# A change to a kernel

A Trainium2 kernel in Tile for eight cores. Each change is traced through the code before it is run; then its result is given, and at the end why.

## The inputs

From the reference program:

~~~python
kernel_name = 'mk_recurrent_d1_jaxref_r8_8102f9'
~~~

The reference program's inputs, by name, type and shape, before any split over the cores:

~~~text
L0_attn_x: bfloat16 [8, 1024, 128]
L0_attn_W_qk: bfloat16 [128, 1024]
L0_attn_b_qk: bfloat16 [1024]
L0_attn_W_v: bfloat16 [128, 512]
L0_attn_b_v: bfloat16 [512]
L0_attn_W_out: bfloat16 [512, 128]
L0_attn_b_out: bfloat16 [128]
L0_attn_ln_gamma: bfloat16 [128]
L0_attn_ln_beta: bfloat16 [128]
L0_ffn_Wg: bfloat16 [8, 128]
L0_ffn_W1: bfloat16 [8, 256, 128]
L0_ffn_b1: bfloat16 [8, 256]
L0_ffn_W2: bfloat16 [8, 256, 128]
L0_ffn_b2: bfloat16 [8, 256]
L0_ffn_W3: bfloat16 [8, 128, 256]
L0_ffn_b3: bfloat16 [8, 128]
~~~

## The kernel

This version passes the check below. Parts that the changes do not touch are left out, as marked.

~~~python
from concourse import mybir
import concourse.bass as bass
BF = mybir.dt.bfloat16
F32 = mybir.dt.float32
U32 = mybir.dt.uint32
I32 = mybir.dt.int32
AF = mybir.ActivationFunctionType
ALU = mybir.AluOpType
AX = mybir.AxisListType
P = 128
NT = 8
H = 8
NE = 8
CAP = 384
NSLOT = NE * CAP
EPS = 1e-5
SHIFT = 40.0
RS2 = 2 ** -0.5
BURST = 25
# ... lines 20 to 27 stand in the diff
    x = ins["L0_attn_x"]
    V, A, G, T, SP = nc.vector, nc.scalar, nc.gpsimd, nc.tensor, nc.sync
    with tc.sbuf_pool(name="c", bufs=1) as c, tc.sbuf_pool(name="w", bufs=2) as w, \
            tc.tile_pool(name="dr", bufs=1, space=bass.MemoryType.DRAM) as dr, \
            tc.psum_pool(name="ps_s", bufs=2) as ps_s, tc.psum_pool(name="ps_o", bufs=1) as ps_o, \
            tc.psum_pool(name="ps_m", bufs=2) as ps_m:
        y_t = {}
        def mt(shape, dt, name):
# ... lines 36 to 41 stand in the diff
        SP.dma_start(out=x_sb[:, 4:8, :], in_=xv[:, 4:8, :])
        wqk = c.tile([P, 1024], BF, name="wqk")
        SP.dma_start(out=wqk[:], in_=ins["L0_attn_W_qk"][:, :])
        wg_n = c.tile([NE, P], BF, name="wg_n")
        SP.dma_start(out=wg_n[:], in_=ins["L0_ffn_Wg"][:, :])
        bqk = c.tile([4, 256], BF, name="bqk")
        SP.dma_start(out=bqk[:], in_=ins["L0_attn_b_qk"][:].rearrange("(c f) -> c f", c=4))
        wv = c.tile([P, 512], BF, name="wv")
        SP.dma_start(out=wv[:], in_=ins["L0_attn_W_v"][:, :])
        A.preload_act_table(AF.Sqrt)
        ident = c.tile([P, P], BF, name="ident")
        G.memset(ident[:], 0.0)
        G.affine_select(out=ident[:], in_=ident[:], pattern=[[-1, P]], compare_op=ALU.not_equal,
                        fill=1.0, base=0, channel_multiplier=1)
        zer = c.tile([P, 3 * P], BF, name="zer")
        V.memset(zer[:], 0.0)
        epst = c.tile([P, 1], F32, name="epst")
        V.memset(epst[:], EPS)
        xg_d = dr.tile([NSLOT, P], BF, name="xg_d")
        eo_d = dr.tile([NSLOT, P], BF, name="eo_d")
        SP.dma_start(out=xg_d[:, :].rearrange("(p a r) h -> p a (r h)", p=P, a=8),
                     in_=zer[:].unsqueeze(1).to_broadcast([P, 8, 3 * P]))
        w1T = c.tile([P, 1, 2048], BF, name="w1T")
        w2T = c.tile([P, 1, 2048], BF, name="w2T")
        w3T = c.tile([P, 2, 1024], BF, name="w3T")
        SP.dma_start_transpose(out=w1T[:], in_=ins["L0_ffn_W1"][:, :, :].rearrange("e f h -> (e f) h"))
        SP.dma_start_transpose(out=w2T[:], in_=ins["L0_ffn_W2"][:, :, :].rearrange("e f h -> (e f) h"))
        b1n = c.tile([NE, 256], BF, name="b1n")
        SP.dma_start(out=b1n[:], in_=ins["L0_ffn_b1"][:, :])
        b2n = c.tile([NE, 256], BF, name="b2n")
        SP.dma_start(out=b2n[:], in_=ins["L0_ffn_b2"][:, :])
        wo = c.tile([P, 4, P], BF, name="wo")
        SP.dma_start(out=wo[:], in_=ins["L0_attn_W_out"][:, :].rearrange("(c p) h -> p c h", p=P))
        SP.dma_start_transpose(out=w3T[:], in_=ins["L0_ffn_W3"][:, :, :].rearrange("e h f -> (e h) f"))
        bvn = c.tile([4, P], BF, name="bvn")
        SP.dma_start(out=bvn[:], in_=ins["L0_attn_b_v"][:].rearrange("(c f) -> c f", c=4))
        bo = c.tile([1, P], BF, name="bo")
        SP.dma_start(out=bo[:], in_=ins["L0_attn_b_out"][:].rearrange("(o h) -> o h", o=1))
        bet = c.tile([P, P], BF, name="bet")
        SP.dma_start(out=bet[:], in_=ins["L0_attn_ln_beta"][:].rearrange("(o h) -> o h", o=1).broadcast_to([P, P]))
        b3b = c.tile([P, NE * P], BF, name="b3b")
        SP.dma_start(out=b3b[:], in_=ins["L0_ffn_b3"][:, :].rearrange("(o e) h -> o (e h)", o=1).broadcast_to([P, NE * P]))
        gam = c.tile([P, P], BF, name="gam")
        SP.dma_start(out=gam[:], in_=ins["L0_attn_ln_gamma"][:].rearrange("(o h) -> o h", o=1).broadcast_to([P, P]))
        iotaE = c.tile([P, 2, NT, NE], U32, name="iotaE")
        G.iota(iotaE[:], pattern=[[0, 2 * NT], [1, NE]], base=0, channel_multiplier=0)
        eC = c.tile([P, NT, NE], F32, name="eC")
        G.iota(eC[:], pattern=[[0, NT], [CAP, NE]], base=0, channel_multiplier=0, allow_small_or_imprecise_dtypes=True)
        onesP = c.tile([P, P], BF, name="onesP")
        G.memset(onesP[:], 1.0)
        lst = c.tile([P, P], BF, name="lst")
        G.affine_select(out=lst[:], in_=onesP[:], pattern=[[1, P]], compare_op=ALU.is_gt,
                        fill=0.0, base=0, channel_multiplier=-1)
# ... lines 95 to 104 left out
        xn = c.tile([P, NT, P], BF, name="xn")
        xnT = c.tile([P, NT * P], BF, name="xnT")
        xT = c.tile([P, NT * P], BF, name="xT")
        def stats(pr):
            V.bn_stats(out=st[:, 2 * pr:2 * pr + 2, :].rearrange("p a b -> p (a b)"),
                       in_=x_sb[:, 2 * pr:2 * pr + 2, :].rearrange("p t d -> p d t"))
        sd = c.tile([P, NT], F32, name="sd")
        def sdev(hf):
            sl = slice(4 * hf, 4 * hf + 4)
            A.activation(out=sd[:, sl], in_=st[:, sl, 2], func=AF.Sqrt, bias=epst[:], scale=1.0 / P)
        def recip(hf):
            sl = slice(4 * hf, 4 * hf + 4)
            V.reciprocal(out=rstd[:, sl], in_=sd[:, sl])
        units_on = []
        def warm(n, cols=384):
            ps = mt([P, 1, 512], F32, "wm") if units_on else ps_s.tile([P, 2, 512], F32, name="s", tag="s")
            for _ in range(n):
                T.matmul(ps[:, 0, 0:cols], zer[:, 0:P], zer[:, 0:cols], start=True, stop=True)
        def norm_x(eng, t):
            eng.tensor_scalar(out=xn[:, t, :], in0=x_sb[:, t, :], scalar1=st[:, t, 1:2], scalar2=rstd[:, t:t + 1],
                              op0=ALU.subtract, op1=ALU.mult)
        lag = []
        hold = [False]
# ... lines 128 to 132 left out
        def flush():
            while lag:
                lag.pop(0)()
        def trans(dst, srcs, name, evict):
            n = len(srcs)
            tp = mt([P, 512], BF, name)
# ... lines 139 to 141 left out
        qT = [c.tile([P, 1024], BF, name=f"qT{i}") for i in range(4)]
        kT = [c.tile([P, 1024], BF, name=f"kT{i}") for i in range(4)]
        vA = c.tile([P, NT, H, 65], BF, name="vA")
        wqk_v = wqk[:].rearrange("p (c f j) -> p c f j", c=4, j=2)
        bqf = c.tile([P, 2, 4], F32, name="bqf")
        def proj(i, j, hf, eng="v"):
            ps = mt([P, 512], F32, "pj")
            T.matmul(ps[:], wqk_v[:, i, :, j], xnT[:, hf * 512:(hf + 1) * 512], start=True, stop=True)
            dst = (qT if j == 0 else kT)[i][:, hf * 512:(hf + 1) * 512]
            evict_later(lambda: V.tensor_scalar(out=dst, in0=ps[:], scalar1=bqf[:, j, i:i + 1], scalar2=None, op0=ALU.add))
        def proj_v(t):
            ps = mt([P, 512], F32, "pv_")
            T.matmul(ps[:], xnT[:, t * P:(t + 1) * P], wv[:], start=True, stop=True)
            evict_later(lambda: V.tensor_copy(out=vA[:, t, :, 0:64], in_=ps[:].rearrange("p (h d) -> p h d", h=H)))
        units = []
        blks = []
        for (i, t0, nt) in [(0, 0, 4), (0, 4, 4), (1, 0, 4), (1, 4, 4), (2, 0, 4), (3, 0, 4), (2, 4, 4),
                            (3, 4, 2), (3, 6, 2)]:
# ... lines 160 to 164 left out
        NU = len(units)
        s_tiles, p_tiles = {}, {}
        emitted = set()
        def S(u):
            emitted.add(u)
            i, t0, nt, kts, b, _ = units[u]
            Q = nt * P
            s = ps_s.tile([P, 2, 512], F32, name="s", tag="s")
            for k, kt in enumerate(kts):
                for a in range(2):
                    T.matmul(s[:, a, k * Q:(k + 1) * Q], kT[i][a * 64:(a + 1) * 64, kt * P:(kt + 1) * P],
                             qT[i][a * 64:(a + 1) * 64, t0 * P:(t0 + nt) * P], start=True, stop=True)
            s_tiles[u] = s
        def E(u):
            pt = w.tile([P, 2, 512], BF, name="pt", tag="pt", bufs=14)
            A.activation(out=pt[:], in_=s_tiles.pop(u)[:], func=AF.Exp, scale=0.125, bias=-SHIFT)
            p_tiles[u] = pt
        o_tiles = {}
        oT = [c.tile([P, 1024], BF, name=f"oT{i}") for i in range(4)]
        rcall = c.tile([P, 2, 4, NT], F32, name="rcall")
        def PV(u):
# ... lines 186 to 194 left out
            pt = p_tiles.pop(u)
# ... lines 196 to 202 left out
        def onorm(b):
            i, t0, nt, _, _ = blks[b]
            o = o_tiles.pop(b)
            if nt <= 2:
                ov = o[:, 0, 0:2 * nt * 65].rearrange("p (a j d) -> p a j d", a=2, j=nt)
            else:
                ov = o[:, :, 0:nt * 65].rearrange("p a (j d) -> p a j d", j=nt)
            on = w.tile([P, nt, 2, 64], BF, name="on", tag="on")
            rc = rcall[:, :, i, t0:t0 + nt]
            V.reciprocal(out=rc, in_=ov[:, :, :, 64])
            V.tensor_tensor(out=on[:].rearrange("p j a d -> p a j d"), in0=ov[:, :, :, 0:64],
                            in1=rc.unsqueeze(3).to_broadcast([P, 2, nt, 64]), op=ALU.mult)
            on_t[b] = on
        def otrans(b):
            i, t0, nt, _, _ = blks[b]
            on = on_t.pop(b)
            trans(oT[i][:, t0 * P:(t0 + nt) * P], [on[:, j, :, :].rearrange("p a d -> p (a d)") for j in range(nt)], "tpo", "v")
        wgT = c.tile([P, 2 * NE], BF, name="wgT")
        slot = c.tile([P, 2, NT], U32, name="slot")
        w12 = c.tile([P, 2, NT], F32, name="w12")
        gt = {}
        def g_wg(part):
            if part == 0:
                gt["sm"] = c.tile([NE, 1], F32, name="wgs")
                V.tensor_reduce(out=gt["sm"][:], in_=wg_n[:], op=ALU.add, axis=AX.X)
            elif part == 1:
                gt["nm"] = c.tile([NE, 1], F32, name="wgm")
# ... lines 230 to 236 left out
        def biasT():
            tp = mt([P, 512], BF, "tpg")
            bv = bqk[:].rearrange("c (f j) -> c f j", j=2)
            for j in range(2):
                T.transpose(tp[:, 4 * j:4 * j + 4], bv[:, :, j], ident[0:4, 0:4])
            V.tensor_copy(out=bqf[:], in_=tp[:, 0:8].rearrange("p (j c) -> p j c", j=2))
        def g_wgT():
            tp = mt([P, 512], BF, "tpg")
            for j in range(2):
                T.transpose(tp[:, 8 * j:8 + 8 * j], gt["hl"][:, j, :], ident[0:8, 0:8])
            V.tensor_copy(out=wgT[:], in_=tp[:, 0:16])
        def g_logits():
# ... lines 249 to 255 left out
        def g_top():
            m8 = c.tile([P, NT, 8], F32, name="m8")
            for t in range(NT):
                V.max(out=m8[:, t, :], in_=gt["lg"][:, t, :])
            gt["m8"] = m8
        def g_idx():
            i8 = c.tile([P, NT, 8], U32, name="i8")
            gt["i8"] = i8
            for t in range(NT):
                V.max_index(out=i8[:, t, :], in_max=gt["m8"][:, t, :], in_values=gt["lg"][:, t, :])
        def g_mask():
            mk = c.tile([P, 2, NT, NE], BF, name="mk")
            V.tensor_tensor(out=mk[:], in0=iotaE[:], op=ALU.is_equal,
                            in1=gt["i8"][:, :, 0:2].rearrange("p t k -> p k t").unsqueeze(3).to_broadcast([P, 2, NT, NE]))
            gt["mk"] = mk
        def g_sum():
            mk = gt["mk"]
            M = c.tile([P, NT, NE], BF, name="M")
            V.tensor_tensor(out=M[:], in0=mk[:, 0, :, :], in1=mk[:, 1, :, :], op=ALU.add)
            gt["M"] = M
        def g_pos():
            M = gt["M"]
            pp = mt([P, NT, NE], F32, "pp")
            T.matmul(pp[:, :, :], lst[:], M[:, :, :], start=True, stop=False)
            for dd in range(1, NT):
                T.matmul(pp[:, dd:NT, :], onesP[:], M[:, 0:NT - dd, :], start=False, stop=(dd == NT - 1))
            posC = c.tile([P, NT, NE], F32, name="posC")
            V.tensor_tensor(out=posC[:], in0=pp[:], in1=eC[:], op=ALU.add)
            gt["posC"] = posC
        def g_slot1():
            ms = c.tile([P, 2, NT, NE], F32, name="ms")
            V.tensor_tensor(out=ms[:], in0=gt["posC"][:].unsqueeze(1).to_broadcast([P, 2, NT, NE]), in1=gt["mk"][:], op=ALU.mult)
            gt["ms"] = ms
        def g_slot2():
            slf = c.tile([P, 2, NT], F32, name="slf")
            V.tensor_reduce(out=slf[:], in_=gt["ms"][:], op=ALU.add, axis=AX.X)
            V.tensor_copy(out=slot[:], in_=slf[:])
        def pop1():
            if lag:
                lag.pop(0)()
        scat = []
        def g_scatter():
            for t in range(NT):
                for k in range(2):
                    ins_ = G.indirect_dma_start(out=xg_d[:, :], out_offset=bass.IndirectOffsetOnAxis(ap=slot[:, k, t:t + 1], axis=0),
                                                in_=xn[:, t, :], in_offset=None, oob_is_err=False)
                    if scat:
                        tc.declare_no_dep(ins_.ins, group="scat", reason="scatters write disjoint rows")
# ... lines 304 to 309 stand in the diff
            V.tensor_tensor(out=d[:], in0=gt["m8"][:, :, 0], in1=gt["m8"][:, :, 1], op=ALU.subtract)
            V.tensor_tensor(out=d[:], in0=d[:], in1=rstd[:], op=ALU.mult)
            A.activation(out=th[:], in_=d[:], func=AF.Tanh, scale=0.5)
            for k in range(2):
                V.tensor_scalar(out=w12[:, k, :], in0=th[:], scalar1=0.5 - k, scalar2=0.5, op0=ALU.mult, op1=ALU.add)
        bT = c.tile([P, 2, 2, NE], F32, name="bT")
        cst = c.tile([P, P], BF, name="cst")
        G.memset(cst[:], 0.0)
        xgT = c.tile([P, NE, CAP], BF, name="xgT")
        sg, hTs = {}, {}
        def consts():
            tp = mt([P, 512], BF, "tpc")
            for k, bn in enumerate((b1n, b2n)):
                bv = bn[:].rearrange("e (c f) -> e f c", c=2)
                for cc in range(2):
                    o = (k * 2 + cc) * 8
                    T.transpose(tp[:, o:o + 8], bv[:, :, cc], ident[0:8, 0:8])
            T.transpose(tp[:, 32:36], bvn[:], ident[0:4, 0:4])
            V.tensor_copy(out=bT[:].rearrange("p k c e -> p (k c e)"), in_=tp[:, 0:32])
            bvb = c.tile([P, 4], BF, name="bvb")
            V.tensor_copy(out=bvb[:], in_=tp[:, 32:36])
            gt["bvb"] = bvb
        def consts2():
            cp = mt([1, P], F32, "cp")
            for i in range(4):
                T.matmul(cp[:], gt["bvb"][:, i:i + 1], wo[:, i, :], start=(i == 0), stop=False)
            T.matmul(cp[:], onesP[0:1, 0:1], bo[:], start=False, stop=True)
            V.tensor_copy(out=cst[0:1, :], in_=cp[:])
        def xload():
            for q in range(4):
                ld = SP.dma_start_transpose(out=xgT[:, 2 * q:2 * q + 2, :].rearrange("p a b -> p (a b)").unsqueeze(1),
                                            in_=xg_d[2 * q * CAP:(2 * q + 2) * CAP, :])
                for si in scat:
                    tc.add_manual_dep(ld.ins, si.name,
                                      mybir.DependencyInfo(mybir.DependencyClass.Sync, mybir.DependencyReason.DATA), reason="all scattered rows")
        def silu(e):
            g = ps_s.tile([P, 2, 512], F32, name="s", tag="s")
            sg[e] = w.tile([P, 2, CAP], BF, name="sg", tag="sg", bufs=8)
            for fc in range(2):
                T.matmul(g[:, fc, 0:CAP], w1T[:, 0, (2 * e + fc) * P:(2 * e + fc + 1) * P], xgT[:, e, :], start=True, stop=True)
            for fc in range(2):
                A.activation(out=sg[e][:, fc, :], in_=g[:, fc, 0:CAP], func=AF.Silu, bias=bT[:, 0, fc, e:e + 1], scale=1.0)
        def vpair(e):
            hT = hTs[e] = w.tile([P, 2, CAP], BF, name="hT", tag="hT", bufs=8)
            for fc in range(2):
                v = mt([P, CAP], F32, "v")[:]
                n = 2 * e + fc
                T.matmul(v, w2T[:, 0, n * P:(n + 1) * P], xgT[:, e, :], start=True, stop=True)
                V.scalar_tensor_tensor(out=hT[:, fc, :], in0=v, scalar=bT[:, 1, fc, e:e + 1], in1=sg[e][:, fc, :], op0=ALU.add, op1=ALU.mult)
        def eout(e):
            flush()
            eo = mt([P, 3, P], F32, "eo")
            for j in range(3):
                for fc in range(2):
                    T.matmul(eo[:, j, :], hTs[e][:, fc, j * P:(j + 1) * P], w3T[:, fc, e * P:(e + 1) * P], start=(fc == 0), stop=(fc == 1))
            eos = w.tile([P, 3, P], BF, name="eos", tag="eos", bufs=3)
            V.tensor_tensor(out=eos[:], in0=eo[:], in1=b3b[:, e * P:(e + 1) * P].unsqueeze(1).to_broadcast([P, 3, P]), op=ALU.add)
            SP.dma_start(out=eo_d[e * CAP:(e + 1) * CAP, :].rearrange("(j p) h -> p j h", p=P), in_=eos[:])
        G2 = c.tile([P, NT, P], F32, name="G2")
        U2 = c.tile([P, NT, P], F32, name="U2")
        bx = c.tile([P, NT, P], F32, name="bx")
        eg = c.tile([P, NT, 2, P], BF, name="eg")
        mo = c.tile([P, NT, P], F32, name="mo")
        def gather():
            for t in range(NT):
                for k in range(2):
                    G.indirect_dma_start(out=eg[:, t, k, :], out_offset=None, in_=eo_d[:, :],
                                         in_offset=bass.IndirectOffsetOnAxis(ap=slot[:, k, t:t + 1], axis=0), oob_is_err=False)
        def comb(t):
            tm = w.tile([P, P], F32, name="tm", tag="tm")
            V.tensor_scalar(out=tm[:], in0=eg[:, t, 0, :], scalar1=w12[:, 0, t:t + 1], scalar2=None, op0=ALU.mult)
            V.scalar_tensor_tensor(out=mo[:, t, :], in0=eg[:, t, 1, :], scalar=w12[:, 1, t:t + 1], in1=tm[:], op0=ALU.mult, op1=ALU.add)
        gth = c.tile([P, NT, P], F32, name="gth")
        gz = c.tile([P, NT, P], F32, name="gz")
        def z0(t0, nt):
            sl = slice(t0, t0 + nt)
            A.activation(out=gth[:, sl, :], in_=mo[:, sl, :], func=AF.Tanh, scale=0.5)
        def z1(t0, nt, eng):
            sl = slice(t0, t0 + nt)
            eng.tensor_scalar(out=gth[:, sl, :], in0=gth[:, sl, :], scalar1=0.5 * RS2, scalar2=0.5 * RS2, op0=ALU.mult, op1=ALU.add)
        def z2(t0, nt, eng):
            sl = slice(t0, t0 + nt)
            eng.tensor_tensor(out=gz[:, sl, :], in0=gth[:, sl, :], in1=mo[:, sl, :], op=ALU.mult)
        def z3(t0, nt, eng):
            sl = slice(t0, t0 + nt)
            eng.tensor_tensor(out=U2[:, sl, :], in0=gz[:, sl, :], in1=bx[:, sl, :], op=ALU.mult)
        def z4(t0, nt, eng):
            sl = slice(t0, t0 + nt)
            eng.tensor_tensor(out=G2[:, sl, :], in0=gz[:, sl, :], in1=gam[:].unsqueeze(1).to_broadcast([P, nt, P]), op=ALU.mult)
        def z5(t0, nt, eng):
            sl = slice(t0, t0 + nt)
            eng.tensor_tensor(out=U2[:, sl, :], in0=U2[:, sl, :], in1=x_sb[:, sl, :], op=ALU.add)
        def ymm(t0, nt, j, pairs=range(4)):
            if t0 not in y_t:
                y_t[t0] = mt([P, nt, P], F32, "y")
            y = y_t[t0]
            sl = slice((t0 + j) * P, (t0 + j + 1) * P)
            if 0 in pairs:
                T.matmul(y[:, j, :], onesP[:], cst[:], start=(j == 0), stop=False)
            for i in pairs:
# ... lines 410 to 417 stand in the diff
                V.bn_aggr(out=st2[:, 0, 1:3], in_=s6[:])
# ... lines 419 to 428 stand in the diff
            st2, rs2 = gt["o", t0]
            A.activation(out=rs2[:], in_=st2[:, :, 2], func=AF.Sqrt, bias=epst[:], scale=1.0 / P)
        def orecip(t0):
            rs2 = gt["o", t0][1]
            V.reciprocal(out=rs2[:], in_=rs2[:])
# ... lines 434 to 620 stand in the diff
~~~

## The check

Each version is built for the chip and then run in the instruction-level simulator with its race detector on. The run must end, and the outputs must be finite and agree with the reference within bounds. A version can fail by a data race, a semaphore race, a deadlock, NaN or inf, wrong values, a read of memory that it has not written, or a refusal by the build. The simulator fills memory that was never written with NaN and refuses most reads of bytes that still belong to an earlier tile. Tile gives a tile its slot at its first write; tiles of one tag take their slots in the order in which the code first writes them, while other ready work may be reordered; a deadlock over slots is found when the kernel is built.

## Change 1, to the kernel above

~~~diff
--- before.py
+++ after.py
@@ -20,8 +20,7 @@
 def input_shard_spec():
     return {"L0_attn_x": (("core_a", "core_b", "hbm"), None, None)}
 def kernel(tc, ins, outs):
-    with tc.manual_schedule():
-        body(tc, ins, outs)
+    body(tc, ins, outs)
 def body(tc, ins, outs):
     nc = tc.nc
     out = outs[0]
@@ -36,6 +35,9 @@
             while len(lag) >= (1 if y_t else 2):
                 lag.pop(0)()
             return ps_m.tile(shape, dt, name=name, tag="m")
+        bad = c.tile([1, 1], I32, name="bad")
+        region = tc.manual_schedule()
+        region.__enter__()
         x_sb = c.tile([P, NT, P], BF, name="x_sb")
         xv = x[0, :, :].rearrange("(p t) d -> p t d", p=P)
         SP.dma_start(out=x_sb[:, 0:4, :], in_=xv[:, 0:4, :])
@@ -304,6 +306,23 @@
                     ins_ = ins_.ins
                     tc.add_to_no_dep_group("scat", ins_)
                     scat.append(ins_)
+        okt = c.tile([P, 2], F32, name="okt")
+        def check_counts():
+            pm = w.tile([P, NT, NE], F32, name="pm")
+            mx = w.tile([P, 1], F32, name="pmx")
+            V.tensor_tensor(out=pm[:], in0=gt["posC"][:], in1=eC[:], op=ALU.subtract)
+            V.tensor_tensor(out=pm[:], in0=pm[:], in1=gt["M"][:], op=ALU.mult)
+            V.tensor_reduce(out=mx[:], in_=pm[:].rearrange("p t e -> p (t e)"), op=ALU.max, axis=AX.X)
+            V.tensor_scalar(out=okt[:, 0:1], in0=mx[:], scalar1=CAP - 0.5, scalar2=None, op0=ALU.is_lt)
+        okr = c.tile([P, 8 * NT], F32, name="okr")
+        def check_sums(part):
+            rc = rcall[:].rearrange("p a i t -> p (a i t)")
+            if part == 0:
+                V.tensor_scalar(out=okr[:], in0=rc, scalar1=1e25, scalar2=okt[:, 0:1], op0=ALU.is_le, op1=ALU.mult)
+            elif part == 1:
+                V.scalar_tensor_tensor(out=okr[:], in0=rc, scalar=1e-30, in1=okr[:], op0=ALU.is_ge, op1=ALU.mult)
+            else:
+                V.tensor_reduce(out=gt["r", 6][:, 2 * P:2 * P + 1], in_=okr[:], op=ALU.min, axis=AX.X)
         def g_weights():
             d = c.tile([P, NT], F32, name="d")
             th = c.tile([P, NT], F32, name="thw")
@@ -410,8 +429,9 @@
                 T.matmul(y[:, j, :], oT[i][:, sl], wo[:, i, :], start=False, stop=(i == 3 and j == nt - 1))
         def ostat(t0, nt):
             y = y_t[t0]
-            st2 = c.tile([P, nt, 3], F32, name=f"st2_{t0}")
-            rs2 = c.tile([P, nt], F32, name=f"rs2_{t0}")
+            if ("o", t0) not in gt:
+                gt["o", t0] = (c.tile([P, nt, 3], F32, name=f"st2_{t0}"), c.tile([P, nt], F32, name=f"rs2_{t0}"))
+            st2, rs2 = gt["o", t0]
             if nt == 1:
                 s6 = c.tile([P, 6], F32, name=f"s6_{t0}")
                 V.bn_stats(out=s6[:], in_=y[:, 0, :])
@@ -419,10 +439,9 @@
             else:
                 for j in range(0, nt, 2):
                     V.bn_stats(out=st2[:, j:j + 2, :].rearrange("p a b -> p (a b)"), in_=y[:, j:j + 2, :].rearrange("p t d -> p d t"))
-            gt["o", t0] = (st2, rs2)
         def onewton(t0, nt, eng):
             st2, rs2 = gt["o", t0]
-            ve = c.tile([P, nt], F32, name=f"ve2_{t0}")
+            ve = w.tile([P, nt], F32, name="ve2", tag="ve2")
             eng.tensor_scalar(out=ve[:], in0=st2[:, :, 2], scalar1=1.0 / P, scalar2=EPS, op0=ALU.mult, op1=ALU.add)
             rsqrt(rs2[:], ve, nt, V=eng)
         def osqrt(t0):
@@ -434,187 +453,274 @@
         def ofin(t0, nt, j):
             y = y_t[t0]
             st2, rs2 = gt["o", t0]
-            if j == 0:
-                gt["r", t0] = c.tile([P, nt, P], BF, name=f"res{t0}")
+            if ("r", t0) not in gt:
+                gt["pad", t0] = 2 if t0 == 6 else 0
+                gt["r", t0] = c.tile([P, nt * P + gt["pad", t0]], BF, name=f"res{t0}")
+                if gt["pad", t0]:
+                    G.memset(gt["r", t0][:, nt * P:], 0.0)
             res = gt["r", t0]
             tmp = w.tile([P, P], F32, name="tmp", tag="tmp", bufs=4)
             V.scalar_tensor_tensor(out=tmp[:], in0=y[:, j, :], scalar=st2[:, j, 1:2], in1=G2[:, t0 + j, :], op0=ALU.subtract, op1=ALU.mult)
-            V.scalar_tensor_tensor(out=res[:, j, :], in0=tmp[:], scalar=rs2[:, j:j + 1], in1=U2[:, t0 + j, :], op0=ALU.mult, op1=ALU.add)
+            V.scalar_tensor_tensor(out=res[:, j * P:(j + 1) * P], in0=tmp[:], scalar=rs2[:, j:j + 1], in1=U2[:, t0 + j, :], op0=ALU.mult, op1=ALU.add)
             if j == nt - 1:
                 y_t.pop(t0)
         def osend(t0, nt):
             res = gt["r", t0]
-            every = c.tile([P, 8, nt * P], BF, name=f"every{t0}")
+            if ("e", t0) not in gt:
+                gt["e", t0] = c.tile([P, 8, nt * P + gt["pad", t0]], BF, name=f"every{t0}")
+            every = gt["e", t0]
             with tc.collective(replica_groups=[list(range(8))], shared_outs=[every[:]], sems=1) as cc:
                 (recv,) = cc.sems
-                inc = cc.remote_dma_broadcast_einops(every[:], res[:].rearrange("p a b -> p (a b)"), remote_sem=recv, repeat="R p f -> S p R f")
+                inc = cc.remote_dma_broadcast_einops(every[:], res[:], remote_sem=recv, repeat="R p f -> S p R f")
                 cc.wait_inc(recv, inc, acquire=[every[:]])
-            gt["e", t0] = every
         def ostore(t0, nt):
-            SP.dma_start(out=out[:, :, :].rearrange("r (p t) h -> p r (t h)", p=P)[:, :, t0 * P:(t0 + nt) * P], in_=gt["e", t0][:])
-        xs = [x_sb[:, t, :] for t in range(NT)]
-        xns = [xn[:, t, :] for t in range(NT)]
-        warm(5)
-        raws = [ps_o.tile([P, 2, 1024], BF, name="o", tag="o"), ps_s.tile([P, 2, 1024], BF, name="s", tag="s")]
-        for t in range(4):
-            T.transpose(raws[0][:, 0, t * P:(t + 1) * P], xs[t], ident[:])
-        stats(0)
-        stats(1)
-        sdev(0)
-        A.activation(out=xT[:, 0:512], in_=raws[0][:, 0, 0:512], func=AF.Copy)
-        for t in range(4, 8):
-            T.transpose(raws[1][:, 0, (t - 4) * P:(t - 3) * P], xs[t], ident[:])
-        warm(5, 256)
-        stats(2)
-        recip(0)
-        stats(3)
-        sdev(1)
-        A.preload_act_table(AF.Exp)
-        A.activation(out=xT[:, 512:1024], in_=raws[1][:, 0, 0:512], func=AF.Copy)
-        norm_x(G, 3)
-        for t in range(3):
-            norm_x(V, t)
-        recip(1)
-        norm_x(G, 7)
-        norm_x(G, 6)
-        biasT()
-        g_wg(0)
-        tpn = mt([P, 512], BF, "tpn")
-        for t in range(4):
-            T.transpose(tpn[:, t * P:(t + 1) * P], xns[t], ident[:])
-        V.tensor_copy(out=xnT[:, 0:512], in_=tpn[:])
-        warm(2, 256)
-        norm_x(V, 4)
-        g_wg(1)
-        norm_x(V, 5)
-        g_wg(2)
-        kq = ps_s.tile([P, 2, 512], F32, name="s", tag="s")
-        T.matmul(kq[:, 0, 0:P], wqk_v[:, 0, :, 1], xnT[:, 0:P], start=True, stop=True)
-        q0 = mt([P, 512], F32, "pj")
-        T.matmul(q0[:, 0:256], wqk_v[:, 0, :, 0], xnT[:, 0:256], start=True, stop=True)
-        T.matmul(kq[:, 1, 0:256], wqk_v[:, 0, :, 0], xnT[:, 256:512], start=True, stop=True)
-        A.activation(out=kT[0][:, 0:P], in_=kq[:, 0, 0:P], func=AF.Identity, bias=bqf[:, 1, 0:1], scale=1.0)
-        A.activation(out=qT[0][:, 256:512], in_=kq[:, 1, 0:256], func=AF.Identity, bias=bqf[:, 0, 0:1], scale=1.0)
-        V.tensor_scalar(out=qT[0][:, 0:256], in0=q0[:, 0:256], scalar1=bqf[:, 0, 0:1], scalar2=None, op0=ALU.add)
-        kr = mt([P, 384], F32, "pj")
-        T.matmul(kr[:], wqk_v[:, 0, :, 1], xnT[:, P:512], start=True, stop=True)
-        V.tensor_scalar(out=kT[0][:, P:512], in0=kr[:], scalar1=bqf[:, 1, 0:1], scalar2=None, op0=ALU.add)
-        S(0)
-        g_wgT()
-        tpn = mt([P, 512], BF, "tpn")
-        for t in range(4, 8):
-            T.transpose(tpn[:, (t - 4) * P:(t - 3) * P], xns[t], ident[:])
-        V.tensor_copy(out=xnT[:, 512:1024], in_=tpn[:])
-        G.memset(vA[:, :, :, 64:65], 1.0)
-        F = {}
-        units_on.append(1)
-        def at(u, *fs):
-            F.setdefault(u, []).extend(fs)
-        at(0, lambda: proj(0, 1, 1), lambda: warm(3, 256))
-        at(1, g_logits, lambda: warm(3, 256))
-        at(2, lambda: proj_v(0), g_top, g_idx)
-        at(3, g_mask, lambda: proj_v(1), g_sum)
-        at(4, g_pos, pop1, g_slot1, lambda: proj_v(2), pop1, g_slot2, g_scatter)
-        at(5, lambda: proj(0, 0, 1))
-        for k in range(5):
-            at(6 + k, lambda k=k: proj_v(3 + k))
-        at(11, lambda: proj(1, 1, 0))
-        at(12, lambda: proj(1, 0, 0))
-        at(14, g_weights, consts)
-        at(17, lambda: proj(1, 1, 1))
-        at(20, lambda: proj(1, 0, 1))
-        at(20, xload)
-        def burst():
+            SP.dma_start(out=out[:, :, :].rearrange("r (p t) h -> p r (t h)", p=P)[:, :, t0 * P:(t0 + nt) * P], in_=gt["e", t0][:, :, 0:nt * P])
+        outblk = [(0, 4), (4, 2), (6, 2)]
+        def slow():
+            for t in range(NT):
+                for i in range(4):
+                    on = w.tile([P, 2, 64], BF, name="fon", tag="fon")
+                    for a in range(2):
+                        r = slice(a * 64, (a + 1) * 64)
+                        s = ps_s.tile([P, 2, 512], F32, name="s", tag="s")
+                        for k in range(2):
+                            T.matmul(s[:, k, :], qT[i][r, t * P:(t + 1) * P], kT[i][r, k * 512:(k + 1) * 512], start=True, stop=True)
+                        nb = w.tile([P, 1], F32, name="fnb", tag="fnb")
+                        V.tensor_reduce(out=nb[:], in_=s[:].rearrange("p a b -> p (a b)"), op=ALU.max, axis=AX.X)
+                        V.tensor_scalar(out=nb[:], in0=nb[:], scalar1=-0.125, scalar2=None, op0=ALU.mult)
+                        pe = w.tile([P, 2, 512], BF, name="pt", tag="pt", bufs=14)
+                        A.activation(out=pe[:], in_=s[:], func=AF.Exp, scale=0.125, bias=nb[:])
+                        tp = ps_o.tile([P, 2, 1024], BF, name="o", tag="o")
+                        for k in range(NT):
+                            T.transpose(tp[:, 0, k * P:(k + 1) * P], pe[:].rearrange("p a b -> p (a b)")[:, k * P:(k + 1) * P], ident[:])
+                        pT = w.tile([P, 2, 512], BF, name="pt", tag="pt", bufs=14)
+                        pv = pT[:].rearrange("p a b -> p (a b)")
+                        V.tensor_copy(out=pv, in_=tp[:, 0, :])
+                        o = mt([P, 65], F32, "fo")
+                        for k in range(NT):
+                            T.matmul(o[:], pv[:, k * P:(k + 1) * P], vA[:, k, 2 * i + a, :], start=(k == 0), stop=(k == NT - 1))
+                        rc = w.tile([P, 1], F32, name="frc", tag="frc")
+                        V.reciprocal(out=rc[:], in_=o[:, 64:65])
+                        V.tensor_scalar(out=on[:, a, :], in0=o[:, 0:64], scalar1=rc[:], scalar2=None, op0=ALU.mult)
+                    tq = mt([P, 512], BF, "ftp")
+                    T.transpose(tq[:, 0:P], on[:].rearrange("p a d -> p (a d)"), ident[:])
+                    V.tensor_copy(out=oT[i][:, t * P:(t + 1) * P], in_=tq[:, 0:P])
+            cb = gz[:].rearrange("p t h -> p (t h)")[:, 0:2 * NT * NE].rearrange("p (k t e) -> p k t e", k=2, t=NT)
+            for k in range(2):
+                V.tensor_tensor(out=cb[:, k, :, :], in0=gt["mk"][:, k, :, :], in1=w12[:, k, :].unsqueeze(2).to_broadcast([P, NT, NE]), op=ALU.mult)
+            V.tensor_tensor(out=cb[:, 0, :, :], in0=cb[:, 0, :, :], in1=cb[:, 1, :, :], op=ALU.add)
+            V.memset(mo[:], 0.0)
             for e in range(NE):
-                silu(e)
-                if e == NE - 1:
-                    S(BURST + 1)
-                if e >= 1:
-                    vpair(e - 1)
-            S(BURST + 2)
-            vpair(NE - 1)
-            eout(0)
-            eout(1)
-            return [lambda e=e: eout(e) for e in range(2, NE)]
-        at(22, lambda: proj(2, 1, 0))
-        at(24, lambda: proj(2, 0, 0))
-        at(33, lambda: proj(2, 1, 1))
-        at(34, consts2)
-        at(35, lambda: proj(3, 1, 0))
-        at(37, lambda: proj(3, 0, 0))
-        at(41, lambda: proj(3, 1, 1))
-        at(44, lambda: proj(2, 0, 1))
-        at(52, lambda: proj(3, 0, 1))
-        at(30, lambda: G.tensor_tensor(out=bx[:], in0=xn[:], in1=bet[:].unsqueeze(1).to_broadcast([P, NT, P]), op=ALU.add))
-        at(33, gather)
-        for t in range(4):
-            at(43 + t, lambda t=t: comb(t))
-            at(54 + t, lambda t=t: comb(4 + t))
-        at(48, lambda: z0(0, 4))
-        at(49, lambda: z1(0, 4, V))
-        at(50, lambda: z2(0, 4, V))
-        at(51, lambda: z4(0, 4, V), lambda: z3(0, 4, V))
-        at(52, lambda: z5(0, 4, V))
-        at(57, lambda: z0(4, 2))
-        at(59, lambda: z0(6, 2))
-        for t0 in (4, 6):
-            at(49 + 2 * t0 - (t0 == 6) * 1, lambda t0=t0: [f(t0, 2, G) for f in (z1, z2, z3, z4, z5)])
-        pvs = {}
-        for b, (i, t0, nt, u0, n) in enumerate(blks):
-            for k in range(n):
-                if b < 6:
-                    s_ = [[6, 7, 8, 9, 10, 11, 12, 13], [15, 15, 16, 16, 17, 18, 19, 20],
-                          [22, 22, 22, 23, 23, 24, 24, 25], [29, 30, 31, 32, 33, 34, 35, 35],
-                          [37, 38, 38, 39, 39, 40, 40, 41], [43, 43, 44, 44, 45, 46, 47, 48]][b][k]
-                elif b == len(blks) - 1:
-                    s_ = u0 + k + 1
-                else:
-                    s_ = u0 + (2 if k <= 1 else k + 1)
-                s_ = max(s_, u0 + k + 1)
-                pvs.setdefault(s_, []).append(u0 + k)
-            last = s_
-            if b < len(blks) - 1:
-                at(last, lambda b=b: onorm(b))
-                at(last + 2, lambda b=b: otrans(b))
-        for j in range(4):
-            at(51 + j // 2, lambda j=j: ymm(0, 4, j))
-            at(54 + j, lambda j=j: ofin(0, 4, j))
-        at(53, lambda: ostat(0, 4), lambda: onewton(0, 4, G))
-        at(57, lambda: osend(0, 4))
-        at(61, lambda: ostore(0, 4))
-        at(62, lambda: ymm(4, 2, 0), lambda: ymm(4, 2, 1), lambda: ostat(4, 2), lambda: onewton(4, 2, V))
-        at(63, lambda: ofin(4, 2, 0), lambda: ofin(4, 2, 1), lambda: osend(4, 2))
-        seq = []
-        for u in range(NU):
-            if u + 1 < NU and u + 1 not in emitted and u != BURST:
-                S(u + 1)
-            E(u)
-            for v in pvs.get(u, []):
+                for hf in range(2):
+                    sl = slice(hf * 512, (hf + 1) * 512)
+                    g = ps_s.tile([P, 2, 512], F32, name="s", tag="s")
+                    ge = w.tile([P, 2, 512], BF, name="pt", tag="pt", bufs=14)
+                    h = w.tile([P, 2, 512], BF, name="pt", tag="pt", bufs=14)
+                    for fc in range(2):
+                        n = slice((2 * e + fc) * P, (2 * e + fc + 1) * P)
+                        T.matmul(g[:, fc, :], w1T[:, 0, n], xnT[:, sl], start=True, stop=True)
+                        A.activation(out=ge[:, fc, :], in_=g[:, fc, :], func=AF.Silu, bias=bT[:, 0, fc, e:e + 1], scale=1.0)
+                        v = mt([P, 512], F32, "fv")
+                        T.matmul(v[:], w2T[:, 0, n], xnT[:, sl], start=True, stop=True)
+                        V.scalar_tensor_tensor(out=h[:, fc, :], in0=v[:], scalar=bT[:, 1, fc, e:e + 1], in1=ge[:, fc, :], op0=ALU.add, op1=ALU.mult)
+                    for j in range(4):
+                        t = hf * 4 + j
+                        eo = mt([P, P], F32, "feo")
+                        for fc in range(2):
+                            T.matmul(eo[:], h[:, fc, j * P:(j + 1) * P], w3T[:, fc, e * P:(e + 1) * P], start=(fc == 0), stop=(fc == 1))
+                        tm = w.tile([P, P], F32, name="tm", tag="tm")
+                        V.tensor_tensor(out=tm[:], in0=eo[:], in1=b3b[:, e * P:(e + 1) * P], op=ALU.add)
+                        V.scalar_tensor_tensor(out=mo[:, t, :], in0=tm[:], scalar=cb[:, 0, t, e:e + 1], in1=mo[:, t, :], op0=ALU.mult, op1=ALU.add)
+            z0(0, NT)
+            for z in (z1, z2, z3, z4, z5):
+                z(0, NT, V)
+            for (t0, nt) in outblk:
+                for j in range(nt):
+                    ymm(t0, nt, j)
+                ostat(t0, nt)
+                onewton(t0, nt, V)
+                for j in range(nt):
+                    ofin(t0, nt, j)
+                osend(t0, nt)
+                ostore(t0, nt)
+        def fast():
+            xs = [x_sb[:, t, :] for t in range(NT)]
+            xns = [xn[:, t, :] for t in range(NT)]
+            warm(5)
+            raws = [ps_o.tile([P, 2, 1024], BF, name="o", tag="o"), ps_s.tile([P, 2, 1024], BF, name="s", tag="s")]
+            for t in range(4):
+                T.transpose(raws[0][:, 0, t * P:(t + 1) * P], xs[t], ident[:])
+            stats(0)
+            stats(1)
+            sdev(0)
+            A.activation(out=xT[:, 0:512], in_=raws[0][:, 0, 0:512], func=AF.Copy)
+            for t in range(4, 8):
+                T.transpose(raws[1][:, 0, (t - 4) * P:(t - 3) * P], xs[t], ident[:])
+            warm(5, 256)
+            stats(2)
+            recip(0)
+            stats(3)
+            sdev(1)
+            A.preload_act_table(AF.Exp)
+            A.activation(out=xT[:, 512:1024], in_=raws[1][:, 0, 0:512], func=AF.Copy)
+            norm_x(G, 3)
+            for t in range(3):
+                norm_x(V, t)
+            recip(1)
+            norm_x(G, 7)
+            norm_x(G, 6)
+            biasT()
+            g_wg(0)
+            tpn = mt([P, 512], BF, "tpn")
+            for t in range(4):
+                T.transpose(tpn[:, t * P:(t + 1) * P], xns[t], ident[:])
+            V.tensor_copy(out=xnT[:, 0:512], in_=tpn[:])
+            warm(2, 256)
+            norm_x(V, 4)
+            g_wg(1)
+            norm_x(V, 5)
+            g_wg(2)
+            kq = ps_s.tile([P, 2, 512], F32, name="s", tag="s")
+            T.matmul(kq[:, 0, 0:P], wqk_v[:, 0, :, 1], xnT[:, 0:P], start=True, stop=True)
+            q0 = mt([P, 512], F32, "pj")
+            T.matmul(q0[:, 0:256], wqk_v[:, 0, :, 0], xnT[:, 0:256], start=True, stop=True)
+            T.matmul(kq[:, 1, 0:256], wqk_v[:, 0, :, 0], xnT[:, 256:512], start=True, stop=True)
+            A.activation(out=kT[0][:, 0:P], in_=kq[:, 0, 0:P], func=AF.Identity, bias=bqf[:, 1, 0:1], scale=1.0)
+            A.activation(out=qT[0][:, 256:512], in_=kq[:, 1, 0:256], func=AF.Identity, bias=bqf[:, 0, 0:1], scale=1.0)
+            V.tensor_scalar(out=qT[0][:, 0:256], in0=q0[:, 0:256], scalar1=bqf[:, 0, 0:1], scalar2=None, op0=ALU.add)
+            kr = mt([P, 384], F32, "pj")
+            T.matmul(kr[:], wqk_v[:, 0, :, 1], xnT[:, P:512], start=True, stop=True)
+            V.tensor_scalar(out=kT[0][:, P:512], in0=kr[:], scalar1=bqf[:, 1, 0:1], scalar2=None, op0=ALU.add)
+            S(0)
+            g_wgT()
+            tpn = mt([P, 512], BF, "tpn")
+            for t in range(4, 8):
+                T.transpose(tpn[:, (t - 4) * P:(t - 3) * P], xns[t], ident[:])
+            V.tensor_copy(out=xnT[:, 512:1024], in_=tpn[:])
+            G.memset(vA[:, :, :, 64:65], 1.0)
+            F = {}
+            units_on.append(1)
+            def at(u, *fs):
+                F.setdefault(u, []).extend(fs)
+            at(0, lambda: proj(0, 1, 1), lambda: warm(3, 256))
+            at(1, g_logits, lambda: warm(3, 256))
+            at(2, lambda: proj_v(0), g_top, g_idx)
+            at(3, g_mask, lambda: proj_v(1), g_sum)
+            at(4, g_pos, pop1, g_slot1, lambda: proj_v(2), pop1, g_slot2, g_scatter)
+            at(5, lambda: proj(0, 0, 1))
+            for k in range(5):
+                at(6 + k, lambda k=k: proj_v(3 + k))
+            at(11, lambda: proj(1, 1, 0))
+            at(12, lambda: proj(1, 0, 0))
+            at(14, g_weights, consts)
+            at(17, lambda: proj(1, 1, 1))
+            at(20, lambda: proj(1, 0, 1))
+            at(20, xload)
+            def burst():
+                for e in range(NE):
+                    silu(e)
+                    if e == NE - 1:
+                        S(BURST + 1)
+                    if e >= 1:
+                        vpair(e - 1)
+                S(BURST + 2)
+                vpair(NE - 1)
+                eout(0)
+                eout(1)
+                return [lambda e=e: eout(e) for e in range(2, NE)]
+            at(22, lambda: proj(2, 1, 0))
+            at(24, lambda: proj(2, 0, 0))
+            at(33, lambda: proj(2, 1, 1))
+            at(34, consts2)
+            at(35, lambda: proj(3, 1, 0))
+            at(37, lambda: proj(3, 0, 0))
+            at(41, lambda: proj(3, 1, 1))
+            at(44, lambda: proj(2, 0, 1))
+            at(52, lambda: proj(3, 0, 1))
+            at(36, check_counts)
+            at(30, lambda: G.tensor_tensor(out=bx[:], in0=xn[:], in1=bet[:].unsqueeze(1).to_broadcast([P, NT, P]), op=ALU.add))
+            at(33, gather)
+            for t in range(4):
+                at(43 + t, lambda t=t: comb(t))
+                at(54 + t, lambda t=t: comb(4 + t))
+            at(48, lambda: z0(0, 4))
+            at(49, lambda: z1(0, 4, V))
+            at(50, lambda: z2(0, 4, V))
+            at(51, lambda: z4(0, 4, V), lambda: z3(0, 4, V))
+            at(52, lambda: z5(0, 4, V))
+            at(57, lambda: z0(4, 2))
+            at(59, lambda: z0(6, 2))
+            for t0 in (4, 6):
+                at(49 + 2 * t0 - (t0 == 6) * 1, lambda t0=t0: [f(t0, 2, G) for f in (z1, z2, z3, z4, z5)])
+            pvs = {}
+            for b, (i, t0, nt, u0, n) in enumerate(blks):
+                for k in range(n):
+                    if b < 6:
+                        s_ = [[6, 7, 8, 9, 10, 11, 12, 13], [15, 15, 16, 16, 17, 18, 19, 20],
+                              [22, 22, 22, 23, 23, 24, 24, 25], [29, 30, 31, 32, 33, 34, 35, 35],
+                              [37, 38, 38, 39, 39, 40, 40, 41], [43, 43, 44, 44, 45, 46, 47, 48]][b][k]
+                    elif b == len(blks) - 1:
+                        s_ = u0 + k + 1
+                    else:
+                        s_ = u0 + (2 if k <= 1 else k + 1)
+                    s_ = max(s_, u0 + k + 1)
+                    pvs.setdefault(s_, []).append(u0 + k)
+                last = s_
+                if b < len(blks) - 1:
+                    at(last, lambda b=b: onorm(b))
+                    at(last + 2, lambda b=b: otrans(b))
+            for j in range(4):
+                at(51 + j // 2, lambda j=j: ymm(0, 4, j))
+                at(54 + j, lambda j=j: ofin(0, 4, j))
+            at(53, lambda: ostat(0, 4), lambda: onewton(0, 4, G))
+            at(57, lambda: osend(0, 4))
+            at(61, lambda: ostore(0, 4))
+            at(62, lambda: ymm(4, 2, 0), lambda: ymm(4, 2, 1), lambda: ostat(4, 2), lambda: onewton(4, 2, V))
+            at(63, lambda: ofin(4, 2, 0), lambda: ofin(4, 2, 1), lambda: osend(4, 2))
+            seq = []
+            for u in range(NU):
+                if u + 1 < NU and u + 1 not in emitted and u != BURST:
+                    S(u + 1)
+                E(u)
+                for v in pvs.get(u, []):
+                    PV(v)
+                hold[0] = u < 58
+                flush()
+                for f in F.get(u, []):
+                    f()
+                if u == BURST:
+                    flush()
+                    hold[0] = False
+                    seq = burst()
+                elif seq:
+                    seq.pop(0)()
+            A.preload_act_table(AF.Sqrt)
+            for v in pvs.get(NU, []):
                 PV(v)
-            hold[0] = u < 58
-            flush()
-            for f in F.get(u, []):
-                f()
-            if u == BURST:
-                flush()
-                hold[0] = False
-                seq = burst()
-            elif seq:
-                seq.pop(0)()
-        A.preload_act_table(AF.Sqrt)
-        for v in pvs.get(NU, []):
-            PV(v)
-        for j in range(2):
-            ymm(6, 2, j, range(3))
-        onorm(len(blks) - 1)
-        otrans(len(blks) - 1)
-        for j in range(2):
-            ymm(6, 2, j, range(3, 4))
-        ostat(6, 2)
-        osqrt(6)
-        orecip(6)
-        ofin(6, 2, 0)
-        ofin(6, 2, 1)
-        osend(6, 2)
-        ostore(4, 2)
-        ostore(6, 2)
+            for j in range(2):
+                ymm(6, 2, j, range(3))
+            onorm(len(blks) - 1)
+            check_sums(0)
+            otrans(len(blks) - 1)
+            check_sums(1)
+            for j in range(2):
+                ymm(6, 2, j, range(3, 4))
+            ostat(6, 2)
+            osqrt(6)
+            orecip(6)
+            ofin(6, 2, 0)
+            check_sums(2)
+            ofin(6, 2, 1)
+            osend(6, 2)
+            ostore(4, 2)
+            ostore(6, 2)
+            okm = c.tile([P, 1], BF, name="okm")
+            V.tensor_reduce(out=okm[:], in_=gt["e", 6][:, :, 2 * P], op=ALU.min, axis=AX.X)
+            fp = mt([1, 1], F32, "fp")
+            T.matmul(fp[:], okm[:], onesP[:, 0:1], start=True, stop=True)
+            V.tensor_scalar(out=bad[:], in0=fp[:], scalar1=P - 0.5, scalar2=None, op0=ALU.is_lt)
+        fast()
+        region.__exit__(None, None, None)
+        flag = nc.values_load(bad[0:1, 0:1], min_val=0, max_val=1)
+        with tc.If(flag != 0):
+            slow()
~~~

### Trace

1. The hunks in order, as inventory.
 - `kernel` no longer wraps `body` in `tc.manual_schedule()`.
 - A `bad` tile ([1,1] I32) is added, then the region is entered by hand.
 - `okt`, `check_counts`, `okr` and `check_sums` are added. They touch `posC`, `M`, `eC`, `rcall` and a pad column of `gt["r", 6]`.
 - `ostat` caches `st2`/`rs2`, and `ve` moves to pool `w`, tag `ve2`.
 - `ofin` makes `res` flat, with two extra columns for t0=6. `osend` caches `every`, and `ostore` drops the pad.
 - `slow()` is new. It uses tags `s`, `o`, `m`, `pt`, `tm` and new small `w` tags.
 - The main sequence becomes `fast()`, with checks and a final reduction into `bad`. The region closes, then `values_load` and `tc.If(flag != 0)` follow.

2. Region and pools. The `with tc.sbuf_pool...` statement now opens outside the region. `__enter__` runs after `bad` is declared, and `__exit__` runs before `values_load`. Does any tile close early? The pools remain open until `body` ends, so everything `slow()` uses is still held. The order inside `fast()` is the old order plus the added calls.

3. Counts check, unit 36. `g_pos` at unit 4 writes `posC` = exclusive position + CAP·e, and `g_sum` at unit 3 writes `M`. `pm` = (posC − eC)·M, shape [P,8,8], is reduced over 64 elements to `mx` [P,1]. `okt[:, 0:1]` is 1.0 if mx < 383.5. The last legal position, 383, gives 1 and position 384 gives 0. `okt[:, 1]` is never written; is it read? The only reader takes `okt[:, 0:1]`. Closed. All tensors are SBUF and F32 or BF16, which suits VectorE.

4. Sums check. `rcall` is [P,2,4,8], so its flat view has 64 columns, equal to `8 * NT`. Is every column written before `check_sums(0)`? The block list for i=0 has (0,4),(4,4); i=1 the same; i=2 (0,4),(4,4); i=3 (0,4),(4,2),(6,2). Each `onorm` writes `rcall[:, :, i, t0:t0 + nt]`, and the last one directly precedes `check_sums(0)`. The cover is complete.
 Values: with `-SHIFT` of 40, exp(−40) is about 4e-18. A sum over 1024 keys of moderate scores is about 4e-15, so the reciprocal is about 2e14. That lies between 1e-30 and 1e25, both normal fp32. `okr` becomes 1 everywhere.
 The `okr` steps are successive reads after writes on VectorE, where the Trainium skill warns that the drain alone does not make them safe. Tile's access tracking places the needed waits.

5. Pad column. Who writes columns 256 and 257 of `res6` before the send? `ofin(6,2,0)` creates a [P,258] tile and issues `G.memset(gt["r", t0][:, nt * P:], 0.0)`. `check_sums(2)` then overwrites column 256 with the minimum. `osend(6,2)` reads all 258 columns: 0–127 from j=0, 128–255 from j=1, 256 from the check, 257 from the memset. No NaN is sent. The GpSimd memset and the VectorE write overlap on one column, and Tile orders that write after write.
 Is `gt["r", 6]` present when `check_sums(2)` runs? `ofin(6,2,0)` precedes it. A minimum of values 0 or 1 stored as BF16 loses nothing and is not a sum. Whether the builder's low-precision check covers a minimum is not shown.

6. Send and store. For t0=0, `res` is [P,512] and `every` [P,8,512]. For t0=4 they are 256 and [P,8,256]; for t0=6, 258 and [P,8,258]. The pattern `"R p f -> S p R f"` now receives a 2-D `res[:]`, as the former rearrange gave. `ostore` slices `0:nt * P` to [P,8,256], which matches the output slice. The output excludes the pad.

7. Flag. `okm` is the min over 8 ranks of `every6[:, :, 256]`, shape [P,1]. `acquire=[every[:]]` covers those bytes ahead of the read. `fp` takes one `m` slot, K=128, one output row and one column: 128 × 1.0 = 128. `is_lt` 127.5 yields 0, so `bad` is int 0. The VectorE PSUM read has one PSUM input, and the output goes to SBUF. Every core receives the same eight pads, so all cores compute the same flag and none enters a collective alone. `bad` is written before `values_load` reads it, through a tracked tile.

8. `ve2`. Calls are `onewton(0,4,G)` at unit 53 and `onewton(4,2,V)` at unit 62. There are two slots under one tag, sized to the larger, and the slow path's third to fifth uses rotate behind their readers. The body of `rsqrt` is left out; its arguments are as before.

9. PSUM. `s` is [P,2,512] F32: two banks × 2 slots = 4. `o` is [P,2,1024] BF16: two banks × 1. `m` is one bank × 2. Total 8. The `slow` tiles: `s`, `tp` (4096 bytes), `fo` [P,65] F32, `ftp` [P,512] BF16, `fv` 2048 bytes, `feo` 512 bytes, `y` up to 2048 bytes. None exceeds its slot, so the total stays 8.

10. Slots in `slow`, which is built even if not run. First trip t=0, i=0, a=0: `s` → `pe` → `tp` → `pT` → `o`, each consumer following its producer. `s` frees after the max and the exp, `tp` after the copy, `o` after `reciprocal` and the scale. `fon` lives through both a, then `ftp` reads it; two slots suffice. The trip t=4, i=2 and the last t=7, i=3 repeat the chain.
 Expert e=0, hf=0: `g`, `ge`, `h`, with fourteen `pt` slots. The `m` order is fv, fv, then feo ×4, each freed by one VectorE read. In the output loop `y` holds one `m` slot until `ofin` has finished; the next `y` uses the other. Does any tile wait for a later one of its tag? No reader depends on a later allocation.

11. `slow` operands. Scores: lhsT [64,128], rhs [64,512], both at start partition 0 or 64, each output one bank. PV: 8 matmuls of 65 columns with start at k=0 and stop at k=7. `cb` is `gz` columns 0–127 as (2,8,8); `z2` overwrites `gz` only after the expert loop. `mo` is memset first. `bx`, `bT`, `cst` and `xnT` were written in `fast` or, as most of `cst` by its memset, before it. `lag`: `mt` pops from the front when long; what it holds at entry depends on `evict_later`, whose lines are left out.

12. Collectives inside `tc.If`. Could a ready signal leave the block and be mistaken for another? Each has its own `sems=1` context and all cores share the flag. How the builder places signals in a branch is not shown, and no printed line breaks it.

13. Space. The main tiles of `c` come to roughly 121 KiB and of `w` to roughly 61 KiB, against about 208 KiB usable. Growth is about 2–3 KiB, well short of the limit.

14. Weighing. No certain fault was found. The riskiest new access is the read of `every6[:, :, 2 * P]`, closed by the memset, by `check_sums(2)` before `osend(6, 2)`, and by the acquire. The remaining risks are the builder's treatment of a collective in a branch and of a BF16 minimum. The forecast is that the fast path gives the former values, the flag is 0 and the check passes.

Verdict before the run: it passes the check (chance of passing: 75 in 100).

### Result

The version passed the check.

## Why change 1 passed

A near version read memory that it had not written, or went out of bounds:

~~~text
concourse.bass_interp.WorkerFailure: Worker process crashed during simulation: 1 (exit code 1), 2 (exit code 1), 3 (exit code 1), 4 (exit code 1), 6 (exit code 1), 7 (exit code 1), 8 (exit code 1)
Worker 1 raised RuntimeError: Attempt to read data for sbuf tensor res6_1823 (id: 207) accessed memory that's partially uninitialized
(The other workers' errors are in this exception's `raised`, and on stderr.)
~~~

From that version to this one:

~~~diff
--- before.py
+++ after.py
@@ -457,4 +457,6 @@
                 gt["pad", t0] = 2 if t0 == 6 else 0
                 gt["r", t0] = c.tile([P, nt * P + gt["pad", t0]], BF, name=f"res{t0}")
+                if gt["pad", t0]:
+                    G.memset(gt["r", t0][:, nt * P:], 0.0)
             res = gt["r", t0]
             tmp = w.tile([P, P], F32, name="tmp", tag="tmp", bufs=4)
~~~

The place that could most easily have broken is the widened send for t0=6. `res6` is [P, 2·128 + 2] = [P,258]. The two `ofin` calls write columns 0–127 and 128–255 through `res[:, j * P:(j + 1) * P]`, and `check_sums(2)` writes only `gt["r", 6][:, 2 * P:2 * P + 1]`, column 256. Apart from the memset, nothing in the fast path writes column 257, yet `osend` sends all of `res[:]`.

The line that keeps it right is `G.memset(gt["r", t0][:, nt * P:], 0.0)`, which fills columns 256 and 257 when the tile is made, before the check overwrites 256.

The near version differs only in lacking that memset and its `if`. Its message names `res6_1823` as "partially uninitialized". That fits column 257 of the broadcast's source. The message does not name the reading instruction, so the broadcast is the likely reader; it is the only printed fast-path read of that column in `res6`.

The deciding rule, that a read of unwritten bytes is refused, comes from the check's description and the message. The receive side holds too: `cc.wait_inc(recv, inc, acquire=[every[:]])` executes nothing by itself, but makes this core's later reads of `every`, the `okm` reduction included, wait for the count.

On a chip. No chip run of this version is shown, and a pass in the simulator leaves that open.

The trace in hindsight. Step 5 decided it: it assigned columns 0–127, 128–255, 256 and 257 to their writers, and the memset closes the last.

Step 10 is false in "`fon` lives through both a, then `ftp` reads it": the transpose of `on` reads it, and `ftp` is the PSUM destination. Its slot conclusion stands.

Step 13's totals rest on a guess, since some tiles are in left-out lines. Its growth of 2–3 KiB is too high: the added tiles are all printed and come to about 1.6 KiB per partition, which leaves its conclusion standing. Step 11 leaves `lag` open, step 12 the collectives inside the arm, step 5 the BF16 minimum. The pass settles that the build accepts them. Whether `slow()` gives right values is not tested by this run if the flag was 0, as step 7 computes. Step 4's sizes assume moderate scores. For step 12, dependents inside an arm wait for that arm's count.

To carry over. When a sent tile is widened by padding, list the writer of every added column before the send: here a check fills one of two pad columns, and only the memset fills the other.
